# A change to a kernel

A Trainium2 kernel in Tile for eight cores. Each change is traced through the code before it is run; then its result is given, and at the end why.

## The inputs

From the reference program:

~~~python
kernel_name = 'mk_prb_d1_jaxref_r4_4d471f'
_drawn_inputs = setup_float32
def setup_float32(seed: int=0):
    np.random.seed(seed)
    _w = jnp.asarray
    def _L0_attn_setup():
        import jax, jax.numpy as jnp
        import numpy as np
        B, T, D, N, R = (2, 512, 256, 16, 64)
        key = jax.random.key(0)
        ks = jax.random.split(key, 8)
        sc = 0.02
        return {'x': jax.random.normal(ks[0], (B, T, D), jnp.float32), 'W_in': jax.random.normal(ks[1], (2 * D, D), jnp.float32) * sc, 'conv_w': jax.random.normal(ks[2], (D, 3), jnp.float32) * sc, 'W_x': jax.random.normal(ks[3], (R + 2 * N, D), jnp.float32) * sc, 'W_dt': jax.random.normal(ks[4], (D, R), jnp.float32) * sc, 'b_dt': jnp.ones((D,), jnp.float32), 'A_log': jnp.full((D, N), -2.0, jnp.float32), 'D_param': jnp.ones((D,), jnp.float32), 'W_C': jax.random.normal(ks[5], (D, N), jnp.float32) * sc, 'W_out': jax.random.normal(ks[6], (D, D), jnp.float32) * sc}
    _L0_attn_in = _L0_attn_setup()
    def _L0_ffn_setup():
        import jax, jax.numpy as jnp
        import numpy as np
        B, C, D = (2, 512, 256)
        I = 512
        E, K = (8, 2)
        CF = 1.25
        key = jax.random.key(0)
        k1, k2, k3, k4 = jax.random.split(key, 4)
        scale = 0.02
        return {'hidden_states': jax.random.normal(k1, (B, C, D), jnp.float32), 'Wg': jax.random.normal(k2, (E, D), jnp.float32) * scale, 'W1': jax.random.normal(k3, (E, D, 2 * I), jnp.float32) * scale, 'W2': jax.random.normal(k4, (E, I, D), jnp.float32) * scale}
    _L0_ffn_in = _L0_ffn_setup()
    _d = {'L0_attn_x': _L0_attn_in['x'], 'L0_attn_W_in': _L0_attn_in['W_in'], 'L0_attn_conv_w': _L0_attn_in['conv_w'], 'L0_attn_W_x': _L0_attn_in['W_x'], 'L0_attn_W_dt': _L0_attn_in['W_dt'], 'L0_attn_b_dt': _L0_attn_in['b_dt'], 'L0_attn_A_log': _L0_attn_in['A_log'], 'L0_attn_D_param': _L0_attn_in['D_param'], 'L0_attn_W_C': _L0_attn_in['W_C'], 'L0_attn_W_out': _L0_attn_in['W_out'], 'L0_ffn_Wg': _L0_ffn_in['Wg'], 'L0_ffn_W1': _L0_ffn_in['W1'], 'L0_ffn_W2': _L0_ffn_in['W2']}
    _x0 = _d['L0_attn_x']
    _d['L0_attn_x'] = jax.random.normal(jax.random.fold_in(jax.random.key(0), 1), (1, 4096, 256), dtype=_x0.dtype)
    del _x0
    return _d
def setup_float32(seed=0):
    import zlib
    import numpy as np
    out = dict(_drawn_inputs(seed))
    spreads = {'L0_attn_b_dt': (1.0, 0.6), 'L0_attn_A_log': (-2.0, 0.6), 'L0_attn_D_param': (1.0, 0.6)}
    factors = {'L0_attn_W_in': 8.0,
     'L0_attn_conv_w': 8.0,
     'L0_attn_W_x': 8.0,
     'L0_attn_W_C': 8.0,
     'L0_attn_W_out': 8.0,
     'L0_ffn_Wg': 29.056,
     'L0_ffn_W1': 25.376,
     'L0_ffn_W2': 25.32}
    for name, (base, spread) in spreads.items():
        noise = np.random.default_rng([zlib.crc32(name.encode()), seed]).standard_normal(out[name].shape)
        drawn = base * np.exp(spread * noise) if base else spread * noise
        out[name] = jnp.asarray(drawn.astype(out[name].dtype))
    for name, factor in factors.items():
        out[name] = (out[name] * factor).astype(out[name].dtype)
    return out
def setup_inputs():
    return {k: jnp.asarray(v).astype(jnp.bfloat16) for k, v in setup_float32(0).items()}
~~~

## The kernel

This version passes the check below.

~~~python
import math
from contextlib import ExitStack
import numpy as np
import ml_dtypes
import concourse.bass as bass
import concourse.tile as tile
from concourse import mybir
from concourse.expressions import smax, smin
AF = mybir.ActivationFunctionType
ALU = mybir.AluOpType
AX = mybir.AxisListType
BF = mybir.dt.bfloat16
I32 = mybir.dt.int32
F16 = mybir.dt.float16
U32 = mybir.dt.uint32
F32 = mybir.dt.float32
G8 = [list(range(8))]
T, D, E, CAP = 4096, 256, 8, 1280
NK = 4
CHK = T // NK
LN_EPS = 1e-5
DT_EPS = 1e-5
NCH = 5
def input_shard_spec():
    return {}
def _tables(nc):
    bf = ml_dtypes.bfloat16
    ident = np.eye(128, dtype=np.float32)
    upper = np.triu(np.ones((128, 128), np.float32), 1)
    sel = np.zeros((128, 2, 32), np.float32)
    for p in range(128):
        for h in range(2):
            sel[p, h, h * 16 + p // 8] = 1.0
    ramp = np.tile(np.arange(128, dtype=np.float32), (128, 1))
    cst = np.concatenate([ident, upper, sel.reshape(128, 64), ramp], axis=1)
    percore = np.zeros((8, 8, 2), np.float32)
    for c in range(8):
        for p in range(8):
            side, k = divmod(p, 4)
            gone = (side == 0 and k == 0 and c == 0) or (side == 1 and k == 3 and c == 7)
            percore[c, p, 0] = 0.0 if gone else 1.0
            percore[c, p, 1] = 1.0 if p < c else 0.0
    own = np.zeros((8, 128, NK), np.float32)
    for c in range(8):
        for k in range(NK):
            own[c, :, k] = c * 512 + k * 128 + np.arange(128) - 2048
    return (nc.inline_tensor(cst.astype(bf), name="cst_tab"),
            nc.inline_tensor(own, name="own_tab"),
            nc.inline_tensor(percore, name="percore_tab"))
def kernel(tc, ins, outs):
    nc = tc.nc
    out = outs[0]
    x = ins["L0_attn_x"]
    cst_d, own_d, pc_d = _tables(nc)
    V, S, PE, PL = nc.vector, nc.scalar, nc.tensor, nc.gpsimd
    groups = [(0, 1), (1, 4)]
    du_d = [nc.dram_tensor(f"du_d{i}", [16, 4, b - a, 8, 128], BF) for i, (a, b) in enumerate(groups)]
    x_d = nc.dram_tensor("x_d", [8, NK, 128, D], BF)
    y_d = nc.dram_tensor("y_d", [NCH, 8, 2, 128, D], BF)
    b_d = [nc.dram_tensor(f"b_d{i}", [16, b - a, 8, 128], BF) for i, (a, b) in enumerate(groups)]
    pid = nc.sync.partition_id()
    with ExitStack() as st:
        st.enter_context(tc.manual_schedule())
        cp = st.enter_context(tc.tile_pool(name="const", bufs=1))
        wk = st.enter_context(tc.tile_pool(name="work", bufs=2))
        ps = st.enter_context(tc.tile_pool(name="ps", bufs=2, space=bass.MemoryType.PSUM))
        ph = st.enter_context(tc.tile_pool(name="ph", bufs=1, space=bass.MemoryType.PSUM))
        pacc = st.enter_context(tc.tile_pool(name="pacc", bufs=1, space=bass.MemoryType.PSUM))
        def pst(shape, dt, name):
            return ps.tile(shape, dt, name=name, tag="ps")
        ab = [0]
        def pht(shape, dt, name):
            ab[0] ^= 1
            return ph.tile(shape, dt, name=name, tag=f"ph{ab[0]}")
        warm = cp.tile([128, 512], BF, name="warm")
        V.memset(warm[:], 0.0)
        S.preload_act_table_set("natural_log_exp_and_others")
        x2 = x[0]
        xt = cp.tile([128, NK, D], BF, name="xt")
        xr = x2.rearrange("(k r) d -> r k d", k=NK)
        nc.sync.dma_start(xt[:], xr[bass.ds(pid * 128, 128)])
        win = cp.tile([128, 4, D], BF, name="win")
        S.dma_start(win[:], ins["L0_attn_W_in"][:, :].rearrange("(a p) d -> p a d", p=128))
        cst = cp.tile([128, 448], BF, name="cst")
        PL.dma_start(cst[:], cst_d[:, :])
        ident = cst[:, 0:128]
        upper = cst[:, 128:256]
        sel = cst[:, 256:320].rearrange("p (h m) -> p h m", h=2)
        ramp = cst[:, 320:448]
        cw = cp.tile([128, 2, 3], BF, name="cw")
        S.dma_start(cw[:], ins["L0_attn_conv_w"][:, :].rearrange("(a p) d -> p a d", p=128))
        hal = cp.tile([8, D], BF, name="hal")
        pc = cp.tile([8, 2], F32, name="pc")
        nc.sync.dma_start(pc[:], pc_d[bass.ds(pid, 1)].rearrange("o p c -> (o p) c"))
        nc.sync.dma_start(hal[0:1], x2[bass.ds(smax(pid * 128 - 1, 0), 1)])
        nc.sync.dma_start(hal[1:4], x2[bass.ds(pid * 128 + CHK - 1, 2 * CHK + 1)][0:2 * CHK + 1:CHK])
        nc.sync.dma_start(hal[4:7], x2[bass.ds(pid * 128 + 128, 2 * CHK + 1)][0:2 * CHK + 1:CHK])
        nc.sync.dma_start(hal[7:8], x2[bass.ds(smin(pid * 128 + 128 + 3 * CHK, T - 1), 1)])
        own = cp.tile([128, NK], F32, name="own")
        wx = cp.tile([96, D], BF, name="wx")
        S.dma_start(wx[:], ins["L0_attn_W_x"][:, :])
        wg = cp.tile([8, D], BF, name="wg")
        nc.sync.dma_start(wg[:], ins["L0_ffn_Wg"][:, :])
        wdt = cp.tile([128, 2, 64], BF, name="wdt")
        PL.dma_start(wdt[:], ins["L0_attn_W_dt"][:, :].rearrange("(a p) d -> p a d", p=128))
        bdt = cp.tile([1, D], BF, name="bdt")
        PL.dma_start(bdt[:], ins["L0_attn_b_dt"][:][None])
        wc = cp.tile([128, 2, 128], BF, name="wc")
        PL.memset(wc[:], 0.0)
        PL.dma_start(wc[:, :, 96:112], ins["L0_attn_W_C"][:, :].rearrange("(a p) d -> p a d", p=128))
        alog = cp.tile([128, 2, 2], BF, name="alog")
        for h in range(2):
            for nh in range(2):
                nc.sync.dma_start(alog[:, h, nh:nh + 1],
                                  ins["L0_attn_A_log"][bass.ds(pid * 16 + h * 128, 16), nh * 8:nh * 8 + 8][:, :, None])
        dpr = cp.tile([128, 2], BF, name="dpr")
        PL.dma_start(dpr[:], ins["L0_attn_D_param"][:].rearrange("(a p) -> p a", p=128))
        wout = cp.tile([128, 2, D], BF, name="wout")
        PL.dma_start(wout[:], ins["L0_attn_W_out"][:, :].rearrange("(a p) d -> p a d", p=128))
        nc.sync.dma_start(own[:], own_d[bass.ds(pid, 1)].rearrange("o p c -> (o p) c"))
        w1 = cp.tile([128, 2, 1024], BF, name="w1")
        w2 = cp.tile([128, 4, D], BF, name="w2")
        nc.sync.dma_start(w1[:], ins["L0_ffn_W1"][bass.ds(pid, 1)].rearrange("o (k p) f -> p (o k) f", p=128))
        ones = cp.tile([128, 512], BF, name="ones")
        PL.memset(ones[:], 1.0)
        cbias = cp.tile([128, 1], F32, name="cbias")
        V.memset(cbias[:], LN_EPS)
        mv = cp.tile([128, NK + 1, 2], F32, name="mv")
        V.memset(mv[:, 0], 1.0)
        wxT = cp.tile([128, 2, 112], BF, name="wxT")
        V.memset(wxT[:], 0.0)
        cwf = cp.tile([128, 2, 3], F32, name="cwf")
        V.tensor_copy(cwf[:], cw[:])
        dg = cp.tile([128, 2, 3, 128], BF, name="dg")
        for a in range(2):
            for j in range(3):
                V.tensor_scalar(dg[:, a, j], ident, cwf[:, a, j:j + 1], None, op0=ALU.mult)
        def transposes(src_views):
            pt = pst([128, 8, 128], BF, "pt")
            for q, v in enumerate(src_views):
                PE.transpose(pt[:, q], v, ident)
            return pt
        def spin(n):
            dum = pst([128, 512], F32, "dum")
            for _ in range(n):
                PE.matmul(dum[:], warm[:, 0:128], warm[:], start=True, stop=True)
        spin(8)
        wcT = cp.tile([128, 2, 2, 3, 128], BF, name="wcT")
        pws = []
        for dk in range(2):
            pw = pht([128, 2, 512], F32, "pw")
            for a in range(2):
                PE.matmul(pw[:, a, 0:384], win[:, a, dk * 128:dk * 128 + 128], dg[:, a].rearrange("p j e -> p (j e)"), start=True, stop=True)
            pws.append(pw)
        S.copy(wcT[:, 0].rearrange("p a j e -> p a (j e)"), pws[0][:, :, 0:384])
        wdT = cp.tile([64, 2, 128], BF, name="wdT")
        wgT = cp.tile([128, 2, 8], BF, name="wgT")
        stt = cp.tile([128, NK + 1, 6], F32, name="stt")
        lnv = cp.tile([128, NK + 1], F32, name="lnv")
        rstd = cp.tile([128, NK + 1], F32, name="rstd")
        xn = cp.tile([128, NK, D], BF, name="xn")
        hn = cp.tile([8, D], BF, name="hn")
        xnT = cp.tile([128, 2, NK, 132], BF, name="xnT")
        def stats(k):
            V.bn_stats(stt[:, k + 1], xt[:, k])
            V.bn_aggr(mv[:, k + 1], stt[:, k + 1])
        def norm(k):
            V.tensor_scalar(xn[:, k], xt[:, k], mv[:, k + 1, 0:1], rstd[:, k + 1:k + 2], op0=ALU.subtract, op1=ALU.mult)
        def rs(q0, q1):
            S.activation(lnv[:, q0:q1], mv[:, q0:q1, 1], AF.Ln, bias=cbias[:])
            S.activation(rstd[:, q0:q1], lnv[:, q0:q1], AF.Exp, scale=-0.5)
        xs = cp.tile([128, 2, 512], BF, name="xs")
        xd = cp.tile([112, 512], BF, name="xd")
        du = [cp.tile([128, 4, b - a, 128], BF, name=f"du{i}") for i, (a, b) in enumerate(groups)]
        xT = cp.tile([128, NK, 2, 128], BF, name="xT")
        wzT = cp.tile([128, 2, 2, 128], BF, name="wzT")
        woT = cp.tile([128, 2, 2, 128], BF, name="woT")
        wcpT = cp.tile([128, 2, 128], BF, name="wcpT")
        sz = cp.tile([128, NK, D], BF, name="sz")
        class Coll:
            def __init__(self, stream, outs_, extra=()):
                self.extra, self.m = list(extra), 0
                self.ctx = tc.collective(replica_groups=G8, shared_outs=outs_ + self.extra, sems=2 if extra else 1, stream=stream)
                self.cc = self.ctx.__enter__()
                self.outs, self.n = outs_, 0
            def send(self, o, i, **kw):
                self.n += self.cc.remote_dma_broadcast_einops(o, i, remote_sem=self.cc.sems[0], **kw)
            def send_extra(self, o, i, **kw):
                self.m += self.cc.remote_dma_broadcast_einops(o, i, remote_sem=self.cc.sems[1], **kw)
            def done(self):
                self.cc.wait_inc(self.cc.sems[0], self.n, acquire=self.outs)
                if self.extra:
                    self.cc.wait_inc(self.cc.sems[1], self.m, acquire=self.extra)
                self.ctx.__exit__(None, None, None)
        def conv(g, part=None, pcv=None):
            k0, k1 = groups[g]
            w = (k1 - k0) * 128
            if pcv is None:
                pcv = pht([128, 2, 512], F32, "pcv")
            for a in (range(2) if part is None else (part,)):
                i = 0
                for j in range(3):
                    for dk in range(2):
                        PE.matmul(pcv[:, a, 0:w], wcT[:, dk, a, j], xnT[:, dk, k0:k1, 1 + j:129 + j], start=(i == 0), stop=(i == 5))
                        i += 1
            if part != 0:
                S.activation(xs[:, :, k0 * 128:k1 * 128], pcv[:, :, 0:w], AF.Silu)
            return pcv
        pds = {}
        def xdbl(g):
            k0, k1 = groups[g]
            cs, w = slice(k0 * 128, k1 * 128), (k1 - k0) * 128
            pxd = pst([112, 512], F32, "pxd")
            for a in range(2):
                PE.matmul(pxd[:, 0:w], wxT[:, a], xs[:, a, cs], start=(a == 0), stop=(a == 1))
            V.tensor_copy(xd[:, cs], pxd[:, 0:w])
            pd = pht([128, 2, 512], F32, "pd")
            for a in range(2):
                PE.matmul(pd[:, a, 0:w], bdt[:, a * 128:a * 128 + 128], ones[0:1, 0:w], start=True, stop=False)
                PE.matmul(pd[:, a, 0:w], wdT[:, a], xd[0:64, cs], start=False, stop=True)
            pds[g] = pd
        def dtu(g, part):
            k0, k1 = groups[g]
            cs, w = slice(k0 * 128, k1 * 128), (k1 - k0) * 128
            duf = du[g][:].rearrange("p q k t -> p q (k t)")
            if part == 0:
                pds[g] = (pds[g], wk.tile([128, 2, 384], F32, name="sp", bufs=1))
                S.activation(pds[g][1][:, :, 0:w], pds[g][0][:, :, 0:w], AF.Softplus)
                return
            sp = pds[g][1]
            V.tensor_scalar(duf[:, 0:2], sp[:, :, 0:w], DT_EPS, None, op0=ALU.add)
            V.tensor_tensor(duf[:, 2:4], duf[:, 0:2], xs[:, :, cs], op=ALU.mult)
        def fw(g, cc):
            k0, k1 = groups[g]
            cc.send(b_d[g][:], xd[64:80, k0 * 128:k1 * 128].rearrange("p (k t) -> p k t", k=k1 - k0), repeat="R n k t -> S n k R t")
            cc.send(du_d[g][:], du[g][:], rearrange="R (S a) q k t -> S a q k R t")
            cc.done()
        ld = {}
        def big(name, bufs=2):
            return wk.tile([128, 2, CHK], BF, name=name, bufs=bufs)
        def c_dt(k):
            g = 0 if k < 1 else 1
            kk = k - groups[g][0]
            dtb = big("dtb", 3)
            for nh in range(2):
                nc.sync.dma_start(dtb[:, nh], du_d[g][:, nh, kk].rearrange("a r t -> a (r t)")[:, None].to_broadcast([16, 8, CHK]))
            ld[k] = [dtb]
        def c_ub(k):
            g = 0 if k < 1 else 1
            kk = k - groups[g][0]
            ub, bb = big("ub"), big("bb")
            for nh in range(2):
                nc.sync.dma_start(bb[:, nh], b_d[g][nh * 8:nh * 8 + 8, kk].rearrange("n r t -> n (r t)")[None].to_broadcast([16, 8, CHK]))
                nc.sync.dma_start(ub[:, nh], du_d[g][:, 2 + nh, kk].rearrange("a r t -> a (r t)")[:, None].to_broadcast([16, 8, CHK]))
            ld[k] += [ub, bb]
        def c_load(k):
            c_dt(k)
            c_ub(k)
        stats(0)
        early = pacc.tile([128, 8, 128], BF, name="early", tag="b1")
        for k in range(NK):
            for dk in range(2):
                PE.transpose(early[:, 2 * k + dk], xt[:, k, dk * 128:dk * 128 + 128], ident)
        pw_ = pst([128, 8, 128], BF, "pw_")
        for a in range(2):
            PE.transpose(pw_[:, a, 0:96], wx[:, a * 128:a * 128 + 128], ident[0:96, 0:96])
            PE.transpose(pw_[0:64, 2 + a], wdt[:, a], ident)
        late = pacc.tile([128, 8, 128], BF, name="late", tag="b0")
        for dk in range(2):
            for a in range(2):
                PE.transpose(late[:, 2 * dk + a], win[:, 2 + a, dk * 128:dk * 128 + 128], ident)
                PE.transpose(late[:, 4 + 2 * dk + a], wout[:, a, dk * 128:dk * 128 + 128], ident)
        spin(5)
        stats(1)
        stats(2)
        V.tensor_scalar(hal[:], hal[:], pc[:, 0:1], None, op0=ALU.mult)
        V.bn_stats(stt[0:8, 0], hal[:])
        V.bn_aggr(mv[0:8, 0], stt[0:8, 0])
        rs(0, 2)
        S.copy(wcT[:, 1].rearrange("p a j e -> p a (j e)"), pws[1][:, :, 0:384])
        stats(3)
        rs(2, 5)
        S.copy(wxT[:, :, 0:80], pw_[:, 0:2, 0:80])
        S.copy(wxT[:, :, 96:112], pw_[:, 0:2, 80:96])
        S.copy(wdT[:], pw_[0:64, 2:4])
        S.preload_act_table_set("silu_and_others")
        norm(0)
        V.tensor_scalar(hn[:], hal[:], mv[0:8, 0, 0:1], rstd[0:8, 0:1], op0=ALU.subtract, op1=ALU.mult)
        pxn = pht([128, 8, 128], BF, "pxn")
        for dk in range(2):
            PE.transpose(pxn[:, dk], xn[:, 0, dk * 128:dk * 128 + 128], ident)
            PE.transpose(pxn[:, 2 + dk, 0:8], hn[:, dk * 128:dk * 128 + 128], ident[0:8, 0:8])
        spin(2)
        V.tensor_copy(xnT[:, :, 0, 2:130], pxn[:, 0:2])
        V.tensor_copy(xnT[:, :, :, 1], pxn[:, 2:4, 0:4])
        V.tensor_copy(xnT[:, :, :, 130], pxn[:, 2:4, 4:8])
        cfw = Coll("fw", [du_d[0][:], b_d[0][:]], extra=[x_d[:, 0:2]])
        for k in range(1, NK):
            norm(k)
        cfw.send_extra(x_d[:, 0:2], xn[:, 0:2], repeat="R p k d -> S R k p d")
        V.tensor_copy(wzT[:].rearrange("p a b d -> p (a b) d"), late[:, 0:4])
        V.tensor_copy(woT[:].rearrange("p a b d -> p (a b) d"), late[:, 4:8])
        conv(0)
        pt = transposes([xn[:, k, dk * 128:dk * 128 + 128] for dk in range(2) for k in range(1, NK)])
        spin(2)
        S.preload_act_table_set("softplus")
        xdbl(0)
        V.tensor_copy(xnT[:, :, 1:NK, 2:130], pt[:, 0:6].rearrange("p (a k) t -> p a k t", a=2))
        V.tensor_copy(xT[:].rearrange("p k a t -> p (k a) t"), early[:])
        dtu(0, 0)
        S.preload_act_table_set("silu_and_others")
        dtu(0, 1)
        fw(0, cfw)
        c_load(0)
        nc.sync.dma_start(w2[:], ins["L0_ffn_W2"][bass.ds(pid, 1)].rearrange("o (k p) f -> p (o k) f", p=128))
        pw_ = pst([128, 4, 128], BF, "pw_")
        for a in range(2):
            PE.transpose(pw_[:, a, 0:8], wg[:, a * 128:a * 128 + 128], ident[0:8, 0:8])
            PE.transpose(pw_[:, 2 + a], wc[:, a], ident)
        V.tensor_copy(wgT[:], pw_[:, 0:2, 0:8])
        V.tensor_copy(wcpT[:], pw_[:, 2:4])
        pcv = conv(1, 0)
        lps = pst([128, NK + 1, 8], F32, "lps")
        for k in range(NK):
            for dk in range(2):
                PE.matmul(lps[:, k], xT[:, k, dk], wgT[:, dk], start=(dk == 0), stop=(dk == 1))
        for dk in range(2):
            PE.matmul(lps[:, NK], ones[:, 0:128], wgT[:, dk], start=(dk == 0), stop=(dk == 1))
        conv(1, 1, pcv)
        sw = cp.tile([128, 8], F32, name="sw")
        lg = cp.tile([128, NK, 8], F32, name="lg")
        tmp = cp.tile([128, NK, 8], F32, name="tmp")
        sh = [128, NK, 8]
        V.tensor_copy(sw[:], lps[:, NK])
        V.tensor_tensor(tmp[:], sw[:, None, :].to_broadcast(sh), mv[:, 1:NK + 1, 0:1].to_broadcast(sh), op=ALU.mult)
        V.tensor_tensor(lg[:], lps[:, 0:NK], tmp[:], op=ALU.subtract)
        V.tensor_tensor(lg[:], lg[:], rstd[:, 1:NK + 1, None].to_broadcast(sh), op=ALU.mult)
        top = cp.tile([128, NK, 8], F32, name="top")
        for k in range(NK):
            V.max(top[:, k], lg[:, k])
        wh = cp.tile([128, NK, 8], U32, name="wh")
        for k in range(NK):
            V.max_index(wh[:, k], top[:, k], lg[:, k])
        e2 = cp.tile([128, NK, 2], F32, name="e2")
        V.tensor_copy(e2[:], wh[:, :, 0:2])
        sh4 = [128, NK, 2, 8]
        oh = cp.tile(sh4, F32, name="oh")
        V.tensor_tensor(oh[:], ramp[:, None, None, 0:8].to_broadcast(sh4), e2[:, :, :, None].to_broadcast(sh4), op=ALU.is_equal)
        mask = cp.tile([128, NK, 8], BF, name="mask")
        V.tensor_tensor(mask[:], oh[:, :, 0], oh[:, :, 1], op=ALU.add)
        cps = pst([1, 32], F32, "cps")
        PE.matmul(cps[:], ones[:, 0:1], mask[:].rearrange("p k e -> p (k e)"), start=True, stop=True)
        g2 = cp.tile([128, NK, 2], F32, name="g2")
        V.tensor_tensor(g2[:, :, 1], top[:, :, 1], top[:, :, 0], op=ALU.subtract)
        V.tensor_scalar(g2[:, :, 0], g2[:, :, 1], -1.0, None, op0=ALU.mult)
        S.activation(g2[:], g2[:], AF.Tanh, scale=0.5)
        cnt = cp.tile([1, 32], BF, name="cnt")
        V.tensor_copy(cnt[:], cps[:])
        cnts = cp.tile([8, NK, 8], BF, name="cnts")
        cc = Coll("cnt", [cnts[:]])
        cc.send(cnts[:].rearrange("r k e -> r (k e)"), cnt[:], repeat="R p f -> S (R p) f")
        cc.done()
        cx = Coll("xall", [x_d[:, 2:4]])
        cx.send(x_d[:, 2:4], xn[:, 2:4], repeat="R p k d -> S R k p d")
        cx.done()
        for q in range(2):
            pz = pst([128, 2, 256], F32, "pz") if q else pht([128, 2, 256], F32, "pz")
            for k in range(2):
                for dk in range(2):
                    PE.matmul(pz[:, k], xnT[:, dk, 2 * q + k, 2:130], wzT[:, dk].rearrange("p a e -> p (a e)"), start=(dk == 0), stop=(dk == 1))
            S.activation(sz[:, 2 * q:2 * q + 2], pz[:], AF.Silu)
        S.preload_act_table_set("softplus")
        cfw = Coll("fw", [du_d[1][:], b_d[1][:]])
        xdbl(1)
        dtu(1, 0)
        S.preload_act_table_set("exp_and_others")
        sc = cp.tile([128, 2, 2], F32, name="sc")
        S.activation(sc[:], alog[:], AF.Exp)
        S.mul(sc[:], sc[:], -1.0)
        dpf = cp.tile([128, 2], F32, name="dpf")
        V.tensor_copy(dpf[:], dpr[:])
        cm = cp.tile([128, 2, 512], BF, name="cm")
        dxs = cp.tile([128, 2, 512], BF, name="dxs")
        for a in range(2):
            V.tensor_scalar(dxs[:, a], xs[:, a], dpf[:, a:a + 1], None, op0=ALU.mult)
        acc = cp.tile([8, NK, 8], F32, name="acc")
        preb = cp.tile([8, NK, 8], BF, name="preb")
        acf = cp.tile([8, NK, 8], BF, name="acf")
        acl = cp.tile([8, NK, 8], BF, name="acl")
        gp = {}
        def gate_a():
            V.tensor_scalar(g2[:], g2[:], 0.5, 0.5, op0=ALU.mult, op1=ALU.add)
            V.tensor_scalar(e10[:], e2[:], float(CAP // 128), None, op0=ALU.mult)
            V.tensor_scalar(ecap[:], e2[:], 256.0, None, op0=ALU.mult)
            V.memset(acc[:, 0], 0.0)
            for k in range(1, NK):
                V.tensor_tensor(acc[:, k], acc[:, k - 1], cnts[:, k - 1], op=ALU.add)
            V.tensor_scalar(preb[:], cnts[:], pc[:, 1:2], None, op0=ALU.mult)
            V.tensor_copy(acf[:], acc[:])
            V.tensor_tensor(acl[:], acc[:], acf[:], op=ALU.subtract)
            pps = pst([128, 32], F32, "pps")
            PE.matmul(pps[:], upper, mask[:].rearrange("p k e -> p (k e)"), start=True, stop=False)
            for i, t_ in enumerate((preb, acf, acl)):
                PE.matmul(pps[:], ones[0:8, 0:128], t_[:].rearrange("p k e -> p (k e)"), start=False, stop=(i == 2))
            gp["pps"] = pps
        s8 = [128, NK, 2]
        e10, ecap, pos, lof, col, far, keep, yix = (cp.tile(s8, F32, name=n_) for n_ in ("e10", "ecap", "pos", "lof", "col", "far", "keep", "yix"))
        posi, loi = (cp.tile(s8, I32, name=n_) for n_ in ("posi", "loi"))
        yiu = cp.tile(s8, U32, name="yiu")
        lhot = cp.tile([128, NK, 2, 128], F16, name="lhot")
        rhot = cp.tile([128, NK, 2, 80], F16, name="rhot")
        tab = cp.tile([128, 8, 10], F16, name="tab")
        tabr = cp.tile([128, 8, 10], F16, name="tabr")
        tsum = cp.tile([128, 10], F32, name="tsum")
        xiu = cp.tile([128, 10], U32, name="xiu")
        def gate_b():
            V.tensor_tensor(oh[:], oh[:], gp["pps"][:].rearrange("p (k e) -> p k e", k=NK)[:, :, None].to_broadcast(sh4), op=ALU.mult)
            V.tensor_reduce(pos[:], oh[:], axis=AX.X, op=ALU.add)
            V.tensor_copy(posi[:], pos[:])
            V.tensor_scalar(loi[:], posi[:], 127, None, op0=ALU.bitwise_and)
            V.tensor_copy(lof[:], loi[:])
            V.tensor_tensor(col[:], pos[:], lof[:], op=ALU.subtract)
            V.scalar_tensor_tensor(col[:], col[:], 1.0 / 128, e10[:], op0=ALU.mult, op1=ALU.add)
            V.tensor_scalar(far[:], pos[:], float(CAP), 1000.0, op0=ALU.is_ge, op1=ALU.mult)
            V.tensor_tensor(col[:], col[:], far[:], op=ALU.add)
            tps = pst([128, 80], F32, "tps")
            c8, l8, o8 = [128, NK, 2, 80], [128, NK, 2, 128], [128, NK, 2, 80]
            V.tensor_tensor(rhot[:], ramp[:, None, None, 0:80].to_broadcast(c8), col[:, :, :, None].to_broadcast(c8), op=ALU.is_equal)
            V.tensor_tensor(lhot[:], ramp[:, None, None].to_broadcast(l8), lof[:, :, :, None].to_broadcast(l8), op=ALU.is_equal)
            PL.tensor_tensor(rhot[:], rhot[:], own[:, :, None, None].to_broadcast(c8), op=ALU.mult)
            for k in range(NK):
                for c in range(2):
                    PE.matmul(tps[:], lhot[:, k, c], rhot[:, k, c], start=(k + c == 0), stop=(k == NK - 1 and c == 1))
            S.copy(tab[:].rearrange("p e h -> p (e h)"), tps[:])
        def tab_send():
            ct = Coll("tab", [tabr[:]])
            ct.send(tabr[:], tab[:], rearrange="R p S c -> S p R c")
            ct.done()
        def gate_c():
            V.tensor_reduce(tsum[:], tabr[:].rearrange("p r c -> p c r"), axis=AX.X, op=ALU.add)
            V.tensor_scalar(xiu[:], tsum[:], 2048.0, None, op0=ALU.add)
        def gate_d():
            V.tensor_scalar(keep[:], pos[:], float(CAP), None, op0=ALU.is_lt)
            V.tensor_tensor(g2[:], g2[:], keep[:], op=ALU.mult)
            V.tensor_scalar(loi[:], posi[:], 8, None, op0=ALU.logical_shift_right)
            V.tensor_tensor(yix[:], pos[:], ecap[:], op=ALU.add)
            V.tensor_copy(lof[:], loi[:])
            V.scalar_tensor_tensor(yix[:], lof[:], 7 * 256.0, yix[:], op0=ALU.mult, op1=ALU.add)
            V.tensor_tensor(yiu[:], yix[:], keep[:], op=ALU.mult)
        def gate_e():
            for k in range(NK):
                for c in range(2):
                    S.activation(gdg[:, k, c], ident, AF.Copy, scale=g2[:, k, c:c + 1])
        gdg = cp.tile([128, NK, 2, 128], BF, name="gdg")
        oacc = [pacc.tile([128, 2, D], F32, name=f"oacc{q}", tag=f"b{q}") for q in range(2)]
        for q in range(2):
            PE.matmul(oacc[q][:], ident, xt[:, 2 * q:2 * q + 2], start=True, stop=False, skip_group_check=True)
        xgs, hins, pjs, hhs = {}, {}, {}, {}
        def m_gather(c):
            xg = wk.tile([128, 2, D], BF, name="xg", bufs=5)
            for i in range(2):
                PL.indirect_dma_start(out=xg[:, i], out_offset=None, in_=x_d[:].rearrange("r k p d -> (r k p) d"),
                                      in_offset=bass.IndirectOffsetOnAxis(ap=xiu[:, 2 * c + i:2 * c + i + 1], axis=0))
            xgs[c] = xg
        def m_tr(c):
            pt = pst([128, 2, 2, 128], BF, "ptr")
            for dk in range(2):
                for i in range(2):
                    PE.transpose(pt[:, dk, i], xgs[c][:, i, dk * 128:dk * 128 + 128], ident)
            xgs[c] = wk.tile([128, 2, 256], BF, name="xgT", bufs=5)
            S.copy(xgs[c][:], pt[:].rearrange("p k i t -> p k (i t)"))
        def m_half(c, o, tag):
            p = ph.tile([128, 4, 256], F32, name="p" + tag, tag=tag)
            for f in range(4):
                for dk in range(2):
                    PE.matmul(p[:, f], w1[:, dk, o + f * 128:o + f * 128 + 128], xgs[c][:, dk], start=(dk == 0), stop=(dk == 1))
            return p
        def m_inp(c):
            hins[c] = wk.tile([128, 4, 256], BF, name="hin", bufs=3)
            S.activation(hins[c][:], m_half(c, 0, "ph0")[:], AF.Gelu)
        def m_gate(c):
            hhs[c] = wk.tile([128, 4, 256], BF, name="hh", bufs=3)
            S.copy(hhs[c][:], m_half(c, 512, "ph1")[:])
        def m_mul(c):
            V.tensor_tensor(hhs[c][:], hhs[c][:], hins.pop(c)[:], op=ALU.mult)
        def m_out(c):
            po = pst([128, 2, D], F32, "pom")
            for i in range(2):
                for f in range(4):
                    PE.matmul(po[:, i], hhs[c][:, f, i * 128:i * 128 + 128], w2[:, f], start=(f == 0), stop=(f == 3))
            yo = wk.tile([128, 2, D], BF, name="yo", bufs=3)
            S.copy(yo[:], po[:])
            if c == 0:
                ycol.append(tc.collective(replica_groups=G8, shared_outs=[y_d[i] for i in range(NCH)], sems=NCH, stream="y"))
                ycol.append(ycol[0].__enter__())
            cy = ycol[1]
            y_inc = cy.remote_dma_broadcast_einops(y_d[c], yo[:], remote_sem=cy.sems[c], repeat="R p i d -> S R i p d")
            if c == NCH - 1:
                for i in range(NCH):
                    cy.wait_inc(cy.sems[i], y_inc, acquire=[y_d[i]])
                ycol[0].__exit__(None, None, None)
        ygs, ycol = {}, []
        def y_gather(k):
            yg = wk.tile([128, 2, D], BF, name="yg", bufs=4)
            for c in range(2):
                PL.indirect_dma_start(out=yg[:, c], out_offset=None, in_=y_d[:].rearrange("c r i p d -> (c r i p) d"),
                                      in_offset=bass.IndirectOffsetOnAxis(ap=yiu[:, k, c:c + 1], axis=0))
            ygs[k] = yg
        def y_comb(k):
            for c in range(2):
                PE.matmul(oacc[k // 2][:, k % 2], gdg[:, k, c], ygs[k][:, c], start=False, stop=False, skip_group_check=True)
        sprev, ats, bxs = {}, {}, {}
        def c_exp(k, i0=0, i1=4):
            for i in range(i0, i1):
                h, nh = divmod(i, 2)
                at = wk.tile([128, CHK], F32, name="at", bufs=10)
                S.activation(at[:], ld[k][0][:, h], AF.Exp, scale=sc[:, h, nh:nh + 1])
                ats[k, i] = at
        def c_bx(n):
            k, i = divmod(n, 4)
            h, nh = divmod(i, 2)
            bx = wk.tile([128, CHK], BF, name="bx", bufs=8)
            (PL if n == 1 or n >= 8 else V).tensor_tensor(bx[:], ld[k][1][:, h], ld[k][2][:, nh], op=ALU.mult)
            bxs[k, i] = bx
        def c_scan(k, i):
            s = wk.tile([128, CHK], BF, name=f"s{i}")
            init = sprev[k - 1, i][:, CHK - 1:CHK] if k else 0.0
            V.tensor_tensor_scan(s[:], ats[k, i][:], bxs[k, i][:], init, op0=ALU.mult, op1=ALU.add)
            sprev[k, i] = s
        srs, pos_ = {}, {}
        sums = {}
        def c_pe(k, i0=0, i1=4):
            if i0 == 0:
                sums[k] = ph.tile([64, 512], F32, name="pss3", tag="ph0") if k == NK - 1 else pst([64, 512], F32, "pss")
            for i in range(i0, i1):
                sv = sprev[k, i][:].rearrange("p (r q t) -> p q r t", r=8, q=2)
                for q in range(2):
                    PE.matmul(sums[k][32 * q:32 * q + 32], sel[:, i // 2], sv[:, q], start=(i == 0), stop=(i == 3), tile_position=(0, 32 * q), skip_group_check=True)
        def c_sum(k):
            ss = wk.tile([64, 8, 64], BF, name="ss")
            S.copy(ss[:].rearrange("p r t -> p (r t)"), sums[k][:])
            sr = cp.tile([128, 4, 64], BF, name=f"sr{k}")
            cb = Coll("bw", [sr[:]])
            cb.send(sr[:], ss[:], rearrange="R (c a) S t -> S (R a) c t", sizes={"c": 4})
            cb.done()
            srs[k] = sr
        def c_fin(k):
            y = wk.tile([128, 2, 128], BF, name="y")
            kt = slice(k * 128, k * 128 + 128)
            V.tensor_tensor(y[:].rearrange("p h (q t) -> p q h t", q=2), srs[k][:].rearrange("p (q h) t -> p q h t", q=2),
                            cm[:, :, kt].rearrange("p h (q t) -> p q h t", q=2), op=ALU.mult)
            V.tensor_tensor(y[:], y[:], dxs[:, :, kt], op=ALU.add)
            pos_[k] = pst([128, 256], F32, "po")
            for a in range(2):
                PE.matmul(pos_[k][:], y[:, a], woT[:, a].rearrange("p a e -> p (a e)"), start=(a == 0), stop=(a == 1))
        def c_res(k):
            res = wk.tile([128, 256], F32, name="res", bufs=4)
            V.tensor_tensor(res[:], pos_.pop(k)[:], sz[:, k], op=ALU.mult)
            return res
        ob = cp.tile([128, NK, D], BF, name="ob")
        class Outs:
            def __init__(self, ks):
                self.ks = ks
                self.og = {k: wk.tile([128, 8, D], BF, name="og") for k in ks}
            def __enter__(self):
                self.ctx = tc.collective(replica_groups=G8, shared_outs=[self.og[k][:] for k in self.ks], sems=len(self.ks), stream="out")
                self.cc = self.ctx.__enter__()
                return self
            def send(self, k):
                V.tensor_tensor(ob[:, k], oacc[k // 2][:, k % 2], rss[k][:], op=ALU.add)
                self.n = self.cc.remote_dma_broadcast_einops(self.og[k][:], ob[:, k], remote_sem=self.cc.sems[self.ks.index(k)], repeat="R p f -> S p R f")
            def __exit__(self, *a):
                for i, k in enumerate(self.ks):
                    self.cc.wait_inc(self.cc.sems[i], self.n, acquire=[self.og[k][:]])
                self.ctx.__exit__(*a)
                for k in self.ks:
                    nc.sync.dma_start(out[0, k * CHK:(k + 1) * CHK].rearrange("(r p) d -> p r d", p=128), self.og[k][:])
        def cmat(a):
            pC = pst([128, 512], F32, "pC")
            PE.matmul(pC[:], wcpT[96:112, a], xd[96:112], start=True, stop=True, tile_position=(96, 0))
            S.copy(cm[:, a], pC[:])
        nb = [0]
        def bx(n=1):
            for _ in range(n):
                if nb[0] < 16:
                    c_bx(nb[0])
                    nb[0] += 1
        def sums_of(k):
            c_pe(k)
            c_sum(k)
        def fin(k):
            c_fin(k)
            rss[k] = c_res(k)
        def m_pair(c):
            m_inp(c)
            m_gate(c)
        def m_pair(c):
            m_inp(c)
            m_gate(c)
        def m_pair(c):
            m_inp(c)
            m_gate(c)
        rss = {}
        c_exp(0)
        gate_a()
        dtu(1, 1)
        bx(2)
        fw(1, cfw)
        gate_b()
        tab_send()
        c_load(1)
        c_dt(2)
        c_exp(1)
        cmat(0)
        cmat(1)
        c_scan(0, 0)
        gate_c()
        for c in range(NCH):
            m_gather(c)
        c_scan(0, 1)
        bx(2)
        c_ub(2)
        c_scan(0, 2)
        m_tr(0)
        c_exp(2, 0, 2)
        m_tr(1)
        c_exp(2, 2, 4)
        spin(6)
        c_scan(0, 3)
        sums_of(0)
        m_pair(0)
        m_tr(2)
        m_pair(1)
        m_tr(3)
        m_tr(4)
        bx(4)
        c_load(3)
        bx(3)
        c_scan(1, 0)
        c_scan(1, 1)
        c_scan(1, 2)
        m_mul(0)
        m_out(0)
        m_pair(2)
        bx()
        c_scan(1, 3)
        m_mul(1)
        m_out(1)
        m_pair(3)
        bx()
        c_scan(2, 0)
        m_mul(2)
        m_out(2)
        m_pair(4)
        bx()
        gate_d()
        c_scan(2, 1)
        m_mul(3)
        m_out(3)
        bx()
        c_exp(3, 0, 1)
        c_scan(2, 2)
        fin(0)
        m_mul(4)
        m_out(4)
        sums_of(1)
        c_exp(3, 1, 4)
        gate_e()
        bx()
        c_scan(2, 3)
        c_scan(3, 0)
        sums_of(2)
        y_gather(0)
        y_gather(1)
        c_scan(3, 1)
        fin(1)
        c_scan(3, 2)
        fin(2)
        c_pe(3, 0, 3)
        y_comb(0)
        c_scan(3, 3)
        c_pe(3, 3, 4)
        with Outs((0, 1)) as oo:
            oo.send(0)
            y_gather(2)
            y_comb(1)
            oo.send(1)
            y_gather(3)
        c_sum(3)
        with Outs((2, 3)) as oo:
            y_comb(2)
            oo.send(2)
            fin(3)
            y_comb(3)
            oo.send(3)
~~~

## The check

Each version is built for the chip and then run in the instruction-level simulator with its race detector on. The run must end, and the outputs must be finite and agree with the reference within bounds. A version can fail by a data race, a semaphore race, a deadlock, NaN or inf, wrong values, a read of memory that it has not written, or a refusal by the build. The simulator fills memory that was never written with NaN and refuses most reads of bytes that still belong to an earlier tile. Tile gives a tile its slot at its first write; tiles of one tag take their slots in the order in which the code first writes them, while other ready work may be reordered; a deadlock over slots is found when the kernel is built.

## Change 1, to the kernel above

~~~diff
--- before.py
+++ after.py
@@ -448,9 +448,8 @@
             V.scalar_tensor_tensor(yix[:], lof[:], 7 * 256.0, yix[:], op0=ALU.mult, op1=ALU.add)
             V.tensor_tensor(yiu[:], yix[:], keep[:], op=ALU.mult)
         def gate_e():
-            for k in range(NK):
-                for c in range(2):
-                    S.activation(gdg[:, k, c], ident, AF.Copy, scale=g2[:, k, c:c + 1])
+            g8 = [128, NK, 2, 128]
+            PL.tensor_tensor(gdg[:], ident[:, None, None].to_broadcast(g8), g2[:, :, :, None].to_broadcast(g8), op=ALU.mult)
         gdg = cp.tile([128, NK, 2, 128], BF, name="gdg")
         oacc = [pacc.tile([128, 2, D], F32, name=f"oacc{q}", tag=f"b{q}") for q in range(2)]
         for q in range(2):
@@ -480,9 +479,14 @@
             S.activation(hins[c][:], m_half(c, 0, "ph0")[:], AF.Gelu)
         def m_gate(c):
             hhs[c] = wk.tile([128, 4, 256], BF, name="hh", bufs=3)
-            S.copy(hhs[c][:], m_half(c, 512, "ph1")[:])
+            pj = m_half(c, 512, "ph1")
+            if c < 2:
+                pjs[c] = pj
+            else:
+                S.copy(hhs[c][:], pj[:])
+                pjs[c] = hhs[c]
         def m_mul(c):
-            V.tensor_tensor(hhs[c][:], hhs[c][:], hins.pop(c)[:], op=ALU.mult)
+            V.tensor_tensor(hhs[c][:], pjs.pop(c)[:], hins.pop(c)[:], op=ALU.mult)
         def m_out(c):
             po = pst([128, 2, D], F32, "pom")
             for i in range(2):
@@ -617,19 +621,21 @@
         gate_c()
         for c in range(NCH):
             m_gather(c)
+        gate_d()
+        gate_e()
         c_scan(0, 1)
         bx(2)
         c_ub(2)
         c_scan(0, 2)
+        c_exp(2, 0, 2)
         m_tr(0)
-        c_exp(2, 0, 2)
+        c_exp(2, 2, 4)
         m_tr(1)
-        c_exp(2, 2, 4)
-        spin(6)
+        spin(4)
         c_scan(0, 3)
-        sums_of(0)
         m_pair(0)
         m_tr(2)
+        sums_of(0)
         m_pair(1)
         m_tr(3)
         m_tr(4)
@@ -638,55 +644,52 @@
         bx(3)
         c_scan(1, 0)
         c_scan(1, 1)
-        c_scan(1, 2)
         m_mul(0)
         m_out(0)
         m_pair(2)
         bx()
-        c_scan(1, 3)
+        c_scan(1, 2)
         m_mul(1)
         m_out(1)
         m_pair(3)
         bx()
-        c_scan(2, 0)
+        c_scan(1, 3)
         m_mul(2)
         m_out(2)
         m_pair(4)
         bx()
-        gate_d()
-        c_scan(2, 1)
+        c_scan(2, 0)
         m_mul(3)
         m_out(3)
         bx()
         c_exp(3, 0, 1)
-        c_scan(2, 2)
+        c_scan(2, 1)
         fin(0)
         m_mul(4)
         m_out(4)
+        bx()
         sums_of(1)
         c_exp(3, 1, 4)
-        gate_e()
-        bx()
+        c_scan(2, 2)
         c_scan(2, 3)
         c_scan(3, 0)
-        sums_of(2)
-        y_gather(0)
-        y_gather(1)
+        for k in range(NK):
+            y_gather(k)
+            if k == 1:
+                sums_of(2)
         c_scan(3, 1)
+        c_scan(3, 2)
         fin(1)
-        c_scan(3, 2)
-        fin(2)
         c_pe(3, 0, 3)
         y_comb(0)
         c_scan(3, 3)
         c_pe(3, 3, 4)
+        y_comb(1)
         with Outs((0, 1)) as oo:
             oo.send(0)
-            y_gather(2)
-            y_comb(1)
             oo.send(1)
-            y_gather(3)
         c_sum(3)
+        fin(2)
         with Outs((2, 3)) as oo:
             y_comb(2)
             oo.send(2)
~~~

### Trace

1. The diff, in its order.
- `gate_e`: eight ScalarE scaled copies become one `PL.tensor_tensor` over `ident`, `g2`, `gdg`, all in SBUF.
- `m_gate`/`m_mul`: for `c < 2` the matmul result stays in PSUM tag `ph1` (bufs=1), held in `pjs`; `hhs[c]` (tag `hh`, bufs=3) is first written in `m_mul`. For `c >= 2` the ScalarE copy into `hhs[c]` stays in `m_gate`.
- `gate_d()`, `gate_e()` move to just after the `m_gather` loop.
- `c_exp(2, ...)` and `m_tr` are exchanged, `spin(6)` becomes `spin(4)`, `sums_of(0)` goes after `m_tr(2)`. Tags `at`, `ps`, `ss`.
- The scans of groups 1 and 2 slip later against the `m_mul`/`m_out`/`m_pair` chain. Tags `bx`, `s0..s3`.
- `y_gather(0..3)` are issued together around `sums_of(2)`; `y_comb(1)` comes before the first `Outs`; `fin(2)` comes after `c_sum(3)`. Tags `yg`, `ps`, `res`, `y`.

2. Is the new `gate_e` operand set legal? `ident[:, None, None]` is [128,1,1,128] broadcast to [128,4,2,128], and `g2[:, :, :, None]` is [128,4,2,1] broadcast to the same. `gdg` is [128,4,2,128] bf16. All are SBUF, so GpSimd's lack of a PSUM port does not matter. `g2` is written by two VectorE instructions, then by `S.activation(g2[:], g2[:], AF.Tanh, scale=0.5)`, by `gate_a`, and by `gate_d`'s `V.tensor_tensor(g2[:], g2[:], keep[:], op=ALU.mult)`, which is now called directly before `gate_e`. The tiles are tracked, so the write from VectorE to the read on GpSimd is ordered. The step closes.

3. Does the early `gate_d` overwrite something still needed? It rewrites `loi` and `lof`. Their earlier readers are `loi` in the copy to `lof`, and `lof` in `col` and in `lhot`, all in `gate_b`, on VectorE before `gate_d`. `posi`, `pos` and `ecap` are ready from `gate_a` and `gate_b`. The gathers read `xiu`, which `gate_d` does not touch. The write to `yiu` precedes all `y_gather`. This closes.

4. Now the `ph1` tile, one slot of 4 x 256 fp32 = 4 KiB, two banks. Trip c=0: `m_half(0, 512, "ph1")` writes it, and its only reader is now `m_mul(0)`. Trip c=1: `m_pair(1)` is called before `m_mul(0)`, so its `ph1` matmuls wait for VectorE to finish `m_mul(0)`. Can `m_mul(0)` be reached without `m_pair(1)`? It needs `pj(0)`, `hin(0)` from Gelu(0), and the first `hh` slot. VectorE work before it is `bx` 4..7, `c_scan(1, 0)` and `c_scan(1, 1)`; these need `at`(1,.) from the early `c_exp(1)` and loads on the sync queue. `bx` 8..10 run on GpSimd. None of that needs `pj(1)`. `hh(0)` is also the first `hh` tile written. This wait therefore resolves.

5. Trip c=2: `m_pair(2)` is called after `m_out(0)` and before `m_mul(1)`. Its matmuls into `ph1` need the slot of `pj(1)`, whose only reader is `V.tensor_tensor(hhs[c][:], pjs.pop(c)[:], hins.pop(c)[:], op=ALU.mult)` with c=1. So the matmuls of `pj(2)` wait for `m_mul(1)`.

6. Does `m_mul(1)` in turn wait for anything after `pj(2)`? Its inputs `pj(1)` and `hin(1)` do not. Its output is `hhs[1]`, and with `c < 2` that is the tile's first write. The tiles of tag `hh` are first written in this code order:
- `hh(0)` at `m_mul(0)`,
- `hh(2)` at `S.copy(hhs[c][:], pj[:])` inside `m_pair(2)`,
- `hh(1)` at `m_mul(1)`,
- `hh(3)` at `m_pair(3)`.
The `tile()` calls are in order 0, 1, 2, but a slot is given at the first write, and the tiles of one tag are first written in code order. So `hh(1)` may get its slot only after `hh(2)` has been written.

7. The chain is then: `m_mul(1)` must come after the first write of `hh(2)`, the ScalarE copy of c=2. That copy reads `pj(2)`. `pj(2)` needs the only `ph1` slot, which `pj(1)` holds. `pj(1)` is released by `m_mul(1)`. This is a cycle. Does the count of slots help? Tag `hh` has three slots, and `hh(0)`, `hh(2)` and `hh(1)` would all fit, so space is not the obstacle; the order within the tag is. Does `hh(0)`'s release matter? No; it is freed after `m_out(0)` and leaves the cycle standing. Reordering other ready work does not help either, since both edges are tag constraints and not queue positions.

8. The same question for the unmodified kernel: there `m_gate(1)` copies `pj(1)` to `hh(1)` on ScalarE at once, so `ph1` is free before `m_pair(2)` and the first writes run 0, 1, 2. The cycle comes from the new branch.

9. Operands of `m_mul`: for c=0,1 one fp32 PSUM input and one bf16 SBUF input on VectorE. The Trainium skill on PSUM allows at most one PSUM tensor input, so this is legal. For `c >= 2`, `pjs[c] = hhs[c]`, in-place as before.

10. The `at` tag, 10 slots: `c_exp(0)`, `c_exp(1)` and `c_exp(2, 0, 2)` fill ten; `c_exp(2, 2, 4)` takes (0,0) and (0,1), freed by `c_scan(0, 0)` and `c_scan(0, 1)`. `c_exp(3, 0, 1)` takes (0,2), and the last three take (0,3), (1,0), (1,1). All those scans stand earlier.

11. The `bx` tag, 8 slots: n=11, 12 and 13 follow `m_pair(2)`, `m_pair(3)` and `m_pair(4)`; n=14 follows `m_out(3)` and n=15 follows `m_out(4)`. n=13 needs scan (1,1), n=14 needs (1,2), n=15 needs (1,3), all called earlier. `c_scan(3, 0)` needs n=12 and the `s0` slot of (1,0), read by `sums_of(1)` and `c_scan(2, 0)`, both earlier. No cycle here.

12. The tail: `yg` has bufs=4 and four gathers, so no slot is reused. They follow the `wait_inc` with `acquire=[y_d[i]]` in `m_out(4)`. `fin(2)` sets `rss[2]` before `oo.send(2)` reads it, and `srs[2]` comes from `sums_of(2)`. `res` has bufs=4. `y_comb(1)` precedes `oo.send(1)`. These close.

13. Weighing: the tail, the gates and the scan slots hold. The one fault is the cycle of steps 5 to 7: `ph1` with one slot against the first-write order of tag `hh`. It does not depend on data or timing and would be met when slots are assigned, before any value is computed. The doubt is how strictly the first-write order of a tag binds under `manual_schedule`; with per-engine order alone, VectorE would reach `m_mul(1)` and the kernel would run. On the rule as stated, a deadlock at build time is the forecast.

Verdict before the run: it deadlocks (chance of passing: 23 in 100).

### Result

The version deadlocked.

~~~text
concourse.bass_interp.DeadlockException: Deadlock detected!
Tile pph1_780 (needed by I-781, InstMatmult from kernel.py::475) is waiting for a slot of tag 'ph1' of pool 'ph' (bufs=1); all of that tag's slots are held by pph1_702.
If the tiles on a line above must be live at the same time, raise bufs= for their tag or give some of them another tag.
Core 0, ins I-782, InstMatmult from kernel.py::475 deadlocked waiting for instruction I-781, InstMatmult from kernel.py::475 to start in instruction I-782
Core 0, ins I-783, InstMatmult from kernel.py::475 deadlocked waiting for instruction I-782, InstMatmult from kernel.py::475 to start in instruction I-783
Core 0, ins I-787, InstMatmult from kernel.py::475 deadlocked waiting for instruction I-786, InstMatmult from kernels/tile_own_c
~~~

## Trying a fix

Steps 5 to 7 found it. pph1_780 is likely pj(2), with I-781 its first matmul, and pph1_702 likely pj(1). Calling m_mul(1) before m_pair(2) restores first writes hh(0), hh(1), hh(2) and lets ph1 free itself, with no added slot.

~~~diff
--- before.py
+++ after.py
@@ -647,8 +647,8 @@
         m_mul(0)
         m_out(0)
+        m_mul(1)
         m_pair(2)
         bx()
         c_scan(1, 2)
-        m_mul(1)
         m_out(1)
         m_pair(3)
~~~

m_mul(1) then needs only pj(1), hin(1) and the second of three hh slots, all available without pj(2), so the ph1 slot is released and m_pair(2) proceeds. hh(3) and hh(4) reuse slots freed by m_out(0) and m_out(1), both earlier. No space is added. VectorE meets m_mul(1) before c_scan(1, 2), which pj(1) does not need. The remaining risk is a fault in the reordered tail that the deadlock hid; recounting its tags shows none. Chance of passing: 85 in 100.

The patched version passed the check.

The run confirms that the patched order builds and passes in the simulator; it was not run on a chip. The patch cures the fault for the check. It keeps both PSUM reads and gives up only the place of `m_mul(1)` behind `c_scan(1, 2)`, so VectorE may wait there for chunk 1. A separate tag for the `hh` tiles of chunks 0 and 1 would also break the cycle, untested here.

## Why change 1 failed

The deciding rule is given with the check: tiles of one tag are first written in code order. The message shows only the `ph1` edge; the `hh` edge comes from that rule. The patched run bears it out. There `m_pair(1)` still stands before `m_mul(0)`, which frees the `ph1` slot that `pj(1)` needs, and the version passes, so a release that stands later in the code is not by itself the fault. Only the place of `m_mul(1)` was changed, which puts the first write of `hh(1)` before that of `hh(2)` and the release of `pj(1)` before the matmuls of `pj(2)`.

Before the change, `m_gate` copied every chunk out of `ph1` on ScalarE at once. That copy was also the first write of `hhs[c]`, so `ph1` was free again before `m_pair(2)` and no first write waited for a later chunk.

On a chip. The build stops while the instructions are being ordered, so no program exists and nothing reaches a chip.

The trace in hindsight. The forecast was right. Steps 5 to 7 decided it.

Step 10 holds on a recount. After the two calls for group 2 there have been twelve `at` tiles, so the four of group 3 reuse the slots of (0,2), (0,3), (1,0) and (1,1), and the scans that free them stand earlier.

The failing run answers the doubt of step 13: the first-write order of a tag binds under `manual_schedule`, since with per-engine order alone `m_mul(1)` would have been reached. The patched version keeps the moved gates and gathers and all the moved scans, and it keeps the PSUM operands of `m_mul` for chunks 0 and 1. So the conclusions of steps 2, 3, 9 and 12 are borne out in the simulator, and no slot cycle showed in the tags of steps 10 and 11.

To carry over. When a change holds a tile's slot for longer or changes the order of the first writes of a tag, list the first writes of each tag involved in code order. Check that the instruction that frees a slot does not stand, directly or through other waits, behind a first write that needs that same slot. Spare slots in the other tag do not help, because its order still binds.
